# A change to a kernel

A Trainium2 kernel in Tile for eight cores. Each change is traced through the code before it is run; then its result is given, and at the end why.

## The reference

~~~python
import numpy as np
import jax
import jax.numpy as jnp
def _softmax(x, axis=-1):
    return jax.nn.softmax(x, axis=axis)
def _gelu(x):
    return jax.nn.gelu(x, approximate=True)
def _silu(x):
    return jax.nn.silu(x)
def _sigmoid(x):
    return jax.nn.sigmoid(x)
def _layernorm(x, axis=-1, eps=1e-05):
    m = jnp.mean(x, axis=axis, keepdims=True)
    v = jnp.var(x, axis=axis, keepdims=True)
    return (x - m) / jnp.sqrt(v + eps)
def _scatter_add(tgt, idx, src, axis=0):
    return tgt.at[idx].add(src)
def _segment_sum(src, seg, n):
    return jax.ops.segment_sum(src, seg, n)
kernel_name = 'mk_sandwich_d1_jaxref_r8_9dc564'
def setup_float32(seed: int=0):
    np.random.seed(seed)
    _w = jnp.asarray
    def _L0_attn_setup():
        import jax, jax.numpy as jnp
        import numpy as np
        D_MODEL = 128
        NHEAD = 16
        D_K = D_MODEL // NHEAD
        MAX_REL = 128
        key = jax.random.key(0)
        ks = jax.random.split(key, 6)
        B, S = (4, 256)
        s = 1.0 / np.sqrt(D_MODEL)
        x = jax.random.normal(ks[0], (B, S, D_MODEL), dtype=jnp.float32)
        W_qkv = jax.random.normal(ks[1], (D_MODEL, 3 * D_MODEL), dtype=jnp.float32) * s
        b_qkv = jnp.zeros((3 * D_MODEL,), dtype=jnp.float32)
        W_out = jax.random.normal(ks[2], (D_MODEL, D_MODEL), dtype=jnp.float32) * s
        b_out = jnp.zeros((D_MODEL,), dtype=jnp.float32)
        rel_bias = jax.random.normal(ks[3], (2 * MAX_REL + 1, NHEAD), dtype=jnp.float32) * 0.02
        return {'x': x, 'W_qkv': W_qkv, 'b_qkv': b_qkv, 'W_out': W_out, 'b_out': b_out, 'rel_bias': rel_bias}
    _L0_attn_in = _L0_attn_setup()
    def _L0_ffn_setup():
        import jax, jax.numpy as jnp
        import numpy as np
        D_IN, D_HID = (128, 512)
        def _ternary(key, shape):
            return jax.random.randint(key, shape, -1, 2).astype(jnp.float32)
        def _tlin(x, w, s):
            return jnp.einsum('bsi,oi->bso', x, w) * s
        key = jax.random.key(0)
        ks = jax.random.split(key, 12)
        inv = lambda fan: 1.0 / np.sqrt(fan).astype(np.float32)
        return {'x': jax.random.normal(ks[0], (4, 256, D_IN), dtype=jnp.float32), 'w1_w': _ternary(ks[1], (D_HID, D_IN)), 'w1_s': jax.random.uniform(ks[2], (D_HID,), dtype=jnp.float32) * inv(D_IN), 'w2_w': _ternary(ks[3], (D_HID, D_IN)), 'w2_s': jax.random.uniform(ks[4], (D_HID,), dtype=jnp.float32) * inv(D_IN), 'h1_w': _ternary(ks[5], (D_HID, D_HID)), 'h1_s': jax.random.uniform(ks[6], (D_HID,), dtype=jnp.float32) * inv(D_HID), 'h2_w': _ternary(ks[7], (D_HID, D_HID)), 'h2_s': jax.random.uniform(ks[8], (D_HID,), dtype=jnp.float32) * inv(D_HID), 'w3_w': _ternary(ks[9], (D_IN, D_HID)), 'w3_s': jax.random.uniform(ks[10], (D_IN,), dtype=jnp.float32) * inv(D_HID)}
    _L0_ffn_in = _L0_ffn_setup()
    _d = {'L0_attn_x': _L0_attn_in['x'], 'L0_attn_W_qkv': _L0_attn_in['W_qkv'], 'L0_attn_b_qkv': _L0_attn_in['b_qkv'], 'L0_attn_W_out': _L0_attn_in['W_out'], 'L0_attn_b_out': _L0_attn_in['b_out'], 'L0_attn_rel_bias': _L0_attn_in['rel_bias'], 'L0_ffn_w1_w': _L0_ffn_in['w1_w'], 'L0_ffn_w1_s': _L0_ffn_in['w1_s'], 'L0_ffn_w2_w': _L0_ffn_in['w2_w'], 'L0_ffn_w2_s': _L0_ffn_in['w2_s'], 'L0_ffn_h1_w': _L0_ffn_in['h1_w'], 'L0_ffn_h1_s': _L0_ffn_in['h1_s'], 'L0_ffn_h2_w': _L0_ffn_in['h2_w'], 'L0_ffn_h2_s': _L0_ffn_in['h2_s'], 'L0_ffn_w3_w': _L0_ffn_in['w3_w'], 'L0_ffn_w3_s': _L0_ffn_in['w3_s']}
    _x0 = _d['L0_attn_x']
    _d['L0_attn_x'] = jax.random.normal(jax.random.fold_in(jax.random.key(0), 1), (8, 256, 128), dtype=_x0.dtype)
    del _x0
    return _d
def reference_float32(L0_attn_x, L0_attn_W_qkv, L0_attn_b_qkv, L0_attn_W_out, L0_attn_b_out, L0_attn_rel_bias, L0_ffn_w1_w, L0_ffn_w1_s, L0_ffn_w2_w, L0_ffn_w2_s, L0_ffn_h1_w, L0_ffn_h1_s, L0_ffn_h2_w, L0_ffn_h2_s, L0_ffn_w3_w, L0_ffn_w3_s):
    def _L0_attn_ref(x, W_qkv, b_qkv, W_out, b_out, rel_bias):
        import jax, jax.numpy as jnp
        import numpy as np
        D_MODEL = 128
        NHEAD = 16
        D_K = D_MODEL // NHEAD
        MAX_REL = 128
        B, S, D = x.shape
        qkv = x @ W_qkv + b_qkv
        qkv = qkv.reshape(B, S, 3, NHEAD, D_K)
        q, k, v = (qkv[:, :, 0], qkv[:, :, 1], qkv[:, :, 2])
        scores = jnp.einsum('bihd,bjhd->bhij', q, k) / jnp.sqrt(jnp.float32(D_K))
        idxs = jnp.arange(S)
        rel = jnp.clip(idxs[:, None] - idxs[None, :] + MAX_REL, 0, 2 * MAX_REL)
        bias = rel_bias[rel]
        scores = scores + jnp.transpose(bias, (2, 0, 1))[None]
        attn = jax.nn.softmax(scores, axis=-1)
        out = jnp.einsum('bhij,bjhd->bihd', attn, v).reshape(B, S, D)
        return out @ W_out + b_out
    def _L0_ffn_ref(x, w1_w, w1_s, w2_w, w2_s, h1_w, h1_s, h2_w, h2_s, w3_w, w3_s):
        import jax, jax.numpy as jnp
        import numpy as np
        D_IN, D_HID = (128, 512)
        def _ternary(key, shape):
            return jax.random.randint(key, shape, -1, 2).astype(jnp.float32)
        def _tlin(x, w, s):
            return jnp.einsum('bsi,oi->bso', x, w) * s
        h = jax.nn.silu(_tlin(x, w1_w, w1_s)) * _tlin(x, w2_w, w2_s)
        h = jax.nn.gelu(_tlin(h, h1_w, h1_s), approximate=False)
        h = jax.nn.gelu(_tlin(h, h2_w, h2_s), approximate=False)
        return _tlin(h, w3_w, w3_s)
    x = L0_attn_x
    x = x + _layernorm(_L0_attn_ref(_layernorm(x, axis=-1), L0_attn_W_qkv, L0_attn_b_qkv, L0_attn_W_out, L0_attn_b_out, L0_attn_rel_bias), axis=-1)
    x = x + _layernorm(_L0_ffn_ref(_layernorm(x, axis=-1), L0_ffn_w1_w, L0_ffn_w1_s, L0_ffn_w2_w, L0_ffn_w2_s, L0_ffn_h1_w, L0_ffn_h1_s, L0_ffn_h2_w, L0_ffn_h2_s, L0_ffn_w3_w, L0_ffn_w3_s), axis=-1)
    return x
_drawn_inputs = setup_float32
def setup_float32(seed=0):
    import zlib
    import numpy as np
    out = dict(_drawn_inputs(seed))
    spreads = {'L0_attn_b_qkv': (0.0, 0.1), 'L0_attn_b_out': (0.0, 0.1)}
    factors = {'L0_attn_rel_bias': 7.081}
    for name, (base, spread) in spreads.items():
        noise = np.random.default_rng([zlib.crc32(name.encode()), seed]).standard_normal(out[name].shape)
        drawn = base * np.exp(spread * noise) if base else spread * noise
        out[name] = jnp.asarray(drawn.astype(out[name].dtype))
    for name, factor in factors.items():
        out[name] = (out[name] * factor).astype(out[name].dtype)
    return out
def setup_inputs():
    return {k: jnp.asarray(v).astype(jnp.bfloat16) for k, v in setup_float32(0).items()}
def reference(**inputs):
    out = reference_float32(**{k: v.astype(jnp.float32) for k, v in inputs.items()})
    return jax.tree.map(lambda v: v.astype(jnp.bfloat16), out)
~~~

## The kernel

This version passes the check below.

~~~python
import math
from contextlib import ExitStack
from concourse import mybir
import concourse.bass as bass
ACT = mybir.ActivationFunctionType
ALU = mybir.AluOpType
AX = mybir.AxisListType
BF = mybir.dt.bfloat16
F32 = mybir.dt.float32
def input_shard_spec():
    return {"L0_attn_x": (("core_a", "core_b", "hbm"), None, None)}
def kernel(tc, ins, outs):
    nc = tc.nc
    out = outs[0]
    x = ins["L0_attn_x"][0]
    P = 128
    EPS = 1e-5
    with ExitStack() as es:
        cp = es.enter_context(tc.sbuf_pool(name="const", bufs=1))
        wk = es.enter_context(tc.sbuf_pool(name="work", bufs=2))
        pp = es.enter_context(tc.sbuf_pool(name="probs", bufs=8))
        ps_o = es.enter_context(tc.psum_pool(name="ps_o", bufs=1))
        ps_m = es.enter_context(tc.psum_pool(name="ps_m", bufs=2))
        ps_w = es.enter_context(tc.psum_pool(name="ps_w", bufs=1))
        es_s = ExitStack()
        ps_s = es_s.enter_context(tc.psum_pool(name="ps_s", bufs=2))
        dp = es.enter_context(tc.tile_pool(name="dram", bufs=1, space=bass.MemoryType.DRAM))
        def masked(t):
            return t.rearrange("p (a w) -> p a w", w=136)[:, :, 0:P].rearrange("p a (g q) -> p a g q", q=32)[:, :, :, 0:8]
        def loads():
            nc.sync.dma_start(out=x_sb[:], in_=x.rearrange("(h p) d -> p h d", p=P))
            rb = ins["L0_attn_rel_bias"]
            nc.scalar.dma_start(out=rb4[:].rearrange("p k h -> p (k h)"), in_=bass.AP(tensor=rb[0:P, :].tensor, offset=0, ap=[[32, P], [1, 48]]))
            nc.sync.dma_start(out=wqkv[:], in_=ins["L0_attn_W_qkv"][:, :])
            nc.sync.dma_start(out=bqr[0:1, :], in_=ins["L0_attn_b_qkv"].rearrange("(o d) -> o d", o=1))
            for nm in ("w2_s", "w1_s"):
                nc.sync.dma_start(out=scl[nm][:], in_=ins["L0_ffn_" + nm].rearrange("(p c) -> p c", c=4))
            nc.sync.dma_start(out=w1n[:], in_=ins["L0_ffn_w1_w"].rearrange("(p c) i -> p c i", c=4))
            nc.sync.dma_start(out=w2n[:], in_=ins["L0_ffn_w2_w"].rearrange("(p c) i -> p c i", c=4))
            nc.sync.dma_start(out=wo[:], in_=ins["L0_attn_W_out"][:, :])
            nc.sync.dma_start(out=bo[0:1, :], in_=ins["L0_attn_b_out"].rearrange("(o d) -> o d", o=1))
        def loads2():
            with nc.allow_non_contiguous_dma(reason="scale column"):
                nc.sync.dma_start(out=s3[:], in_=ins["L0_ffn_w3_s"].rearrange("(p o) -> p o", o=1))
            for nm in ("h1_s", "h2_s"):
                nc.sync.dma_start(out=scl[nm][:], in_=ins["L0_ffn_" + nm].rearrange("(p c) -> p c", c=4))
        def ct(shape, dt, nm):
            return cp.tile(shape, dt, name=nm)
        ones = ct([P, 2 * P], BF, "ones")
        ident = ct([P, P], BF, "ident")
        e127 = ct([P, P + 1], BF, "e127")
        sel0 = ct([P, P], BF, "sel0")
        mhalf = ct([P, 2], F32, "mhalf")
        dz = ct([P, 512], BF, "dz")
        warm = ct([P, 2], F32, "warm")
        x_sb = ct([P, 2, P], BF, "x_sb")
        rbc = ct([P, 3, 16], BF, "rbc")
        rb4 = ct([P, 3, 16], BF, "rb4")
        wqkv = ct([P, 3 * P], BF, "wqkv")
        bqr = ct([P, 3 * P], BF, "bqr")
        bqm = ct([P, 544], BF, "bqm")
        w1n = ct([P, 4, P], BF, "w1n")
        w2n = ct([P, 4, P], BF, "w2n")
        h1n = ct([P, 4, 512], BF, "h1n")
        h2n = ct([P, 4, 512], BF, "h2n")
        w3n = ct([P, 512], BF, "w3n")
        wo = ct([P, P], BF, "wo")
        bo = ct([P, P], BF, "bo")
        s3 = ct([P, 1], BF, "s3")
        scl = {nm: ct([P, 4], BF, "sc_" + nm) for nm in ("w1_s", "w2_s", "h1_s", "h2_s")}
        sf = {nm: ct([P, 4], F32, "sf_" + nm) for nm in ("w1_s", "w2_s", "h1_s", "h2_s")}
        ext_sb = ct([16, 512], BF, "ext_sb")
        ext_d = dp.tile([16, 512], BF, name="ext_d")
        raw_d = dp.tile([16, 512], BF, name="raw_d")
        tb = [ct([P, 8, 258], BF, f"tb{g}") for g in range(2)]
        st = ct([P, 2, 6], F32, "st")
        mv = ct([P, 2, 2], F32, "mv")
        ve0 = ct([P, 2], F32, "ve0")
        ve0p = ct([P, 2], F32, "ve0p")
        ebias = ct([P, 1], F32, "ebias")
        wqm = ct([P, 544], BF, "wqm")
        xc = ct([P, 2, P], F32, "xc")
        hn = ct([P, 2, P], BF, "hn")
        hTj = ct([P, 2, 2, 64], BF, "hTj")
        qm = [ct([P, 4, P], BF, f"qm{h}") for h in range(2)]
        kT = ct([P, 2, P], BF, "kT")
        vext = ct([P, 2, 16, 9], BF, "vext")
        w1T = ct([P, 4, P], BF, "w1T")
        w2T = ct([P, 4, P], BF, "w2T")
        h1T = ct([P, 4, 4, P], BF, "h1T")
        h2T = ct([P, 4, 4, P], BF, "h2T")
        w3T = ct([P, 4, P], BF, "w3T")
        dgs = {nm: ct([P, 4, P], BF, "dg_" + nm) for nm in ("w1_s", "w2_s")}
        dg3 = ct([P, P], BF, "dg3")
        icent = ct([P, P], BF, "icent")
        woc = ct([P, P], BF, "woc")
        boc = ct([P, P], BF, "boc")
        mo = ct([P, 2], F32, "mo")
        mo2 = ct([P, 2], F32, "mo2")
        hTjf = hTj[:].rearrange("p j r s -> p j (r s)")
        V, S, T, G = nc.vector, nc.scalar, nc.tensor, nc.gpsimd
        cur = {"wk": wk}
        def pow_rs(ve, n, tagn):
            rs = cur["wk"].tile([P, n], F32, name="rs", tag="rs" + tagn)
            G.tensor_tensor(out=rs[:], in0=ve, in1=mhalf[:, 0:n], op=ALU.pow)
            return rs
        def diag(eng, nm, c):
            eng.tensor_scalar(out=dgs[nm][:, c, :], in0=ident[:], scalar1=sf[nm][:, c:c + 1], scalar2=None, op0=ALU.mult)
        def keep_warm(tile_, n, w=512):
            for c in range(0, n * w, P):
                T.matmul(tile_[:, c % w:c % w + P], ones[:, 0:P], dz[:, 0:P], start=True, stop=True)
        def small_w(wn, nm, pst):
            for c in range(4):
                T.matmul(pst[:, c, :], wn[:, c, :], dgs[nm][:, c, :], start=True, stop=True)
        def big_w(wn, c2, pool, tag):
            pst = pool.tile([P, 2, 4, P], BF, name="wt_ps", tag=tag)
            for c in range(2):
                for e in range(4):
                    T.transpose(pst[:, c, e, :], wn[:, 2 * c2 + c, :].rearrange("p (q e) -> p e q", e=4)[:, e, :], ident[:])
            return pst
        def big_ev(eng, pst, wT, c2):
            dst = wT[:, 2 * c2:2 * c2 + 2, :, :]
            eng.copy(out=dst, in_=pst[:]) if eng is S else eng.tensor_copy(out=dst, in_=pst[:])
        def attn_scores(half, gp, J):
            s_ps = s0_ps if (half, gp, J) == (0, 0, 0) else ps_s.tile([P, 2, 4, P], F32, name="s_ps", tag="s")
            for g2 in range(2):
                g = 2 * gp + g2
                rows = slice(32 * g, 32 * g + 32)
                T.matmul(s_ps[:, g2, :, :].rearrange("p a i -> p (a i)"), kT[rows, J, :], qm[half][rows, :, :].rearrange("p a i -> p (a i)"), start=True, stop=True)
            return s_ps
        def attn_exp(s_ps):
            pe_ = pp.tile([P, 8, P], BF, name="pexp", tag="pexp")
            S.activation(pe_[:], s_ps[:].rearrange("p g a i -> p (g a) i"), ACT.Exp, scale=1.0 / math.sqrt(8.0))
            return pe_
        def attn_mul(eng, half, gp, J, pe_, pm, k0, k1):
            u0 = P * half - 2 * J + 2
            eng.tensor_tensor(out=pm[:, k0:k1, :], in0=pe_[:, k0:k1, :], in1=tb[gp][:, k0:k1, u0:u0 + P], op=ALU.mult)
        def attn_av(half, gp, J, pm, heads=range(8)):
            for hh in heads:
                h = 8 * gp + hh
                T.matmul(o_all[:, half, h, :], pm[:, hh, :], vext[:, J, h, :], start=(half + gp + J + hh == 0), stop=True, skip_group_check=True)
        chk = ct([P, 112], BF, "chk")
        cjunk = ct([1, 112], F32, "cjunk")
        n_f = ct([1, 1], F32, "n_f")
        n_i = ct([1, 1], mybir.dt.int32, "n_i")
        def in_range(src, n, lo, hi, dst):
            ge = wk.tile([P, n], F32, name="ge", tag=f"ge{n}")
            le = wk.tile([P, n], F32, name="le", tag=f"le{n}")
            G.tensor_scalar(out=ge[:], in0=src, scalar1=lo, scalar2=None, op0=ALU.is_ge)
            G.tensor_scalar(out=le[:], in0=src, scalar1=hi, scalar2=None, op0=ALU.is_le)
            G.tensor_tensor(out=dst, in0=ge[:], in1=le[:], op=ALU.mult)
        rdens = ct([P, 32], F32, "rdens")
        def check():
            V.scalar_tensor_tensor(out=chk[:, 0:32], in0=rdens[:], scalar=1e-30, in1=rdens[:], op0=ALU.max, op1=ALU.is_equal)
            V.scalar_tensor_tensor(out=chk[:, 32:64], in0=rdens[:], scalar=1e20, in1=rdens[:], op0=ALU.min, op1=ALU.is_equal)
        def check_ext():
            in_range(rb4[:].rearrange("p k h -> p (k h)"), 48, -20.0, 20.0, chk[:, 64:112])
        def check_all():
            n_ps = ps_o.tile([P, 112], F32, name="n_ps", tag="o")
            T.matmul(n_ps[0:1, :], ones[:, 0:1], chk[:], start=True, stop=True)
            S.activation(cjunk[:], n_ps[0:1, :], ACT.Copy, accum_out=n_f[:])
            S.copy(out=n_i[:], in_=n_f[:])
        class Tail:
            def __init__(self, half):
                self.half = half
                self.split = 2
                self.zpool = None
            def ps(self, shape, dt, nm):
                pool, tag = self.pool
                return pool.tile(shape, dt, name=nm, tag=tag)
            def sm(self, n, nm):
                return cur["wk"].tile([P, n], F32, name=nm)
            def recip(self):
                self.rden = rdens[:, 16 * self.half:16 * self.half + 16]
                V.reciprocal(out=self.rden, in_=o_all[:, self.half, :, 8])
            def onorm2(self):
                on = cur["wk"].tile([P, 16, 8], BF, name="on")
                V.tensor_tensor(out=on[:], in0=o_all[:, self.half, :, 0:8], in1=self.rden.unsqueeze(2).to_broadcast([P, 16, 8]), op=ALU.mult)
                self.on = on[:]
            def otr(self, on):
                self.ot_ps = self.ps([P, P], BF, "ot_ps")
                T.transpose(self.ot_ps[:], on.rearrange("p h d -> p (h d)"), ident[:])
            def yproj(self):
                oT = cur["wk"].tile([P, P], BF, name="oT")
                V.tensor_copy(out=oT[:], in_=self.ot_ps[:])
                self.y_ps = self.ps([P, P], F32, "y_ps")
                T.matmul(self.y_ps[:], ones[:, 0:P], boc[:], start=True, stop=False)
                T.matmul(self.y_ps[:], oT[:], woc[:], start=False, stop=True)
            def mean_sq(self, src, nm):
                sq = cur["wk"].tile([P, P], F32, name="sq")
                var = self.sm(1, nm)
                S.activation(sq[:], src, ACT.Square, scale=1.0 / math.sqrt(P), bias=ebias[:], accum_out=var[:])
                return var
            def stats(self, src, eng, between=None):
                if eng is S:
                    return self.mean_sq(src, "ves")
                st1 = self.sm(6, "st1")
                V.bn_stats(out=st1[:], in_=src)
                mv1 = self.sm(2, "mv1")
                V.bn_aggr(out=mv1[:], in_=st1[:])
                if between:
                    between()
                ve = self.sm(1, "ve1")
                V.tensor_scalar(out=ve[:], in0=mv1[:, 1:2], scalar1=EPS, scalar2=None, op0=ALU.add)
                return ve
            def bn(self, eng=V, between=None):
                self.s1 = self.stats(self.y_ps[:], eng, between)
                self.r1 = pow_rs(self.s1[:], 1, "1")
            def cov(self):
                xy = cur["wk"].tile([P, P], F32, name="xy")
                self.cov2 = self.sm(1, "cov2")
                V.scalar_tensor_tensor(out=xy[:], in0=self.y_ps[:], scalar=2.0 / P, in1=xc[:, self.half, :], op0=ALU.mult, op1=ALU.mult, accum_out=self.cov2[:])
            def rq(self):
                self.q1 = self.sm(1, "q1")
                V.reciprocal(out=self.q1[:], in_=self.s1[:])
            def rs2a(self):
                self.a2 = self.sm(1, "a2")
                V.scalar_tensor_tensor(out=self.a2[:], in0=self.q1[:], scalar=-EPS, in1=ve0p[:, self.half:self.half + 1], op0=ALU.mult, op1=ALU.add)
            def rs2b(self):
                ve2 = self.sm(1, "ve2")
                V.scalar_tensor_tensor(out=ve2[:], in0=self.r1[:], scalar=self.cov2[:], in1=self.a2[:], op0=ALU.mult, op1=ALU.add)
                self.r2 = pow_rs(ve2[:], 1, "2")
            def res1(self):
                self.x1c = cur["wk"].tile([P, P], F32, name="x1c")
                V.scalar_tensor_tensor(out=self.x1c[:], in0=self.y_ps[:], scalar=self.r1[:], in1=xc[:, self.half, :], op0=ALU.mult, op1=ALU.add)
            def h2n(self, eng=V):
                h2 = cur["wk"].tile([P, P], BF, name="h2")
                if eng is S:
                    S.activation(h2[:], self.x1c[:], ACT.Identity, scale=self.r2[:])
                else:
                    V.tensor_scalar(out=h2[:], in0=self.x1c[:], scalar1=self.r2[:], scalar2=None, op0=ALU.mult)
                self.h2_ps = self.ps([P, P], BF, "h2_ps")
                T.transpose(self.h2_ps[:], h2[:], ident[:])
            def h2c(self, eng=V):
                self.h2t = cur["wk"].tile([P, P], BF, name="h2t")
                if eng is S:
                    S.copy(out=self.h2t[:], in_=self.h2_ps[:])
                else:
                    V.tensor_copy(out=self.h2t[:], in_=self.h2_ps[:])
            def x1f(self, dst=None):
                self.x1 = dst or cur["wk"].tile([P, P], F32, name="x1")
                G.tensor_scalar(out=self.x1[:], in0=self.x1c[:], scalar1=mv[:, self.half, 0:1], scalar2=None, op0=ALU.add)
            def z(self, k):
                if k == 0:
                    self.zs = []
                    self.gg = cur["wk"].tile([P, 4, P], BF, name="gg")
                    self.z2 = cur["wk"].tile([P, 4, P], BF, name="z2")
                    self.f0 = cur["wk"].tile([P, 4, P], BF, name="f0")
                    self.th = cur["wk"].tile([P, 4, P], F32, name="th")
                    self.f = [self.f0[:, c, :] for c in range(4)]
                    self.nf = []
                w = (w1T, w2T)[k]
                n = self.split if k == 0 else 1
                for b in range(n):
                    pool, tag = self.zpool if k and self.zpool else self.pool
                    z = pool.tile([P, 4 // n, P], F32, name="z", tag=tag)
                    for c in range(4 // n):
                        T.matmul(z[:, c, :], w[:, b * (4 // n) + c, :], self.h2t[:], start=True, stop=True)
                    self.zs.append(z)
            def zpart(self, k):
                return self.zs[k][:] if self.split == 2 else self.zs[0][:, 2 * k:2 * k + 2, :]
            def tanh(self):
                if self.split == 2:
                    for k in range(2):
                        S.activation(self.th[:, 2 * k:2 * k + 2, :], self.zs[k][:], ACT.Tanh, scale=0.5)
                else:
                    S.activation(self.th[:], self.zs[0][:], ACT.Tanh, scale=0.5)
            def cz(self, n=1):
                w = 4 // n
                for k in range(n):
                    S.copy(out=self.z2[:, w * k:w * k + w, :], in_=self.zs[-1][:, w * k:w * k + w, :])
            def glu(self, k):
                sl = slice(2 * k, 2 * k + 2)
                V.scalar_tensor_tensor(out=self.gg[:, sl, :], in0=self.th[:, sl, :], scalar=1.0, in1=self.zpart(k), op0=ALU.add, op1=ALU.mult)
            def fm(self, k):
                sl = slice(2 * k, 2 * k + 2)
                V.tensor_tensor(out=self.f0[:, sl, :], in0=self.gg[:, sl, :], in1=self.z2[:, sl, :], op=ALU.mult)
            def hid(self, c, wT, sname, dst=None):
                pool, tag = self.hpool[c]
                zp = pool.tile([P, P], F32, name="zh", tag=tag)
                for e in range(4):
                    T.matmul(zp[:], wT[:, c, e, :], self.f[e], start=(e == 0), stop=(e == 3))
                g = dst[c] if dst else cur["wk"].tile([P, P], BF, name="fh", tag=f"fh{sname}{c}")
                self.gt = getattr(self, "gt", [])[-3:] + [g]
                S.activation(g[:], zp[:], ACT.Gelu, scale=sf[sname][:, c:c + 1])
                self.nf.append(g[:])
                if c == 3:
                    self.f, self.nf = self.nf, []
            def fmm(self, es_):
                if es_[0] == 0:
                    self.f_ps = self.ps([P, P], F32, "f_ps")
                for e in es_:
                    T.matmul(self.f_ps[:], self.f[e], w3T[:, e, :], start=(e == 0), stop=(e == 3))
            def fin1(self, eng=V):
                self.r3 = pow_rs(self.stats(self.f_ps[:], eng)[:], 1, "3")
            def fin2(self, dst=None):
                yo = dst or cur["wk"].tile([P, P], BF, name="yo")
                V.scalar_tensor_tensor(out=yo[:], in0=self.f_ps[:], scalar=self.r3[:], in1=self.x1[:], op0=ALU.mult, op1=ALU.add)
                return yo
        def shifted():
            with tc.sbuf_pool(name="shift", bufs=1) as sp, tc.sbuf_pool(name="shiftw", bufs=2) as sw:
                cur["wk"] = sw
                raw_ps = ps_m.tile([16, 512], F32, name="raw_ps", tag="mm")
                ext_mm(raw_ps, rb4)
                raw_sb = sp.tile([16, 512], BF, name="raw_sb")
                V.tensor_copy(out=raw_sb[:], in_=raw_ps[:])
                nc.sync.dma_start(out=raw_d[:], in_=raw_sb[:])
                fbs = []
                bp = sp.tile([P, 2, 16, 4, 64], BF, name="bp")
                qb = sp.tile([P, 2, 4, P], BF, name="qb")
                on = sp.tile([P, 2, 16, 8], BF, name="on_s")
                for half in range(2):
                    V.tensor_copy(out=qb[:, half, :, :], in_=qm[half][:])
                    bt = sw.tile([P, 16, 4 * 64], BF, name="bt")
                    src = raw_d[:, :]
                    nc.sync.dma_start(out=bt[:], in_=bass.AP(tensor=src.tensor, offset=src.offset + P * half, ap=[[1, P], [512, 16], [1, 256]]))
                    for q in range(4):
                        V.tensor_copy(out=bp[:, half, :, q, :], in_=bt[:].rearrange("p h (s q) -> p h q s", q=4)[:, :, 3 - q, :])
                with tc.For_i(0, 2, 1, hint_engines=()) as hi:
                    qh = sw.tile([P, 4, P], BF, name="qh")
                    V.tensor_copy(out=qh[:].rearrange("p a i -> p (a i)"), in_=qb[:, bass.ds(hi, 1), :, :].rearrange("p o a i -> p (o a i)"))
                    for g in range(4):
                        rows = slice(32 * g, 32 * g + 32)
                        st_ = sw.tile([P, 4, 2, P], F32, name="st_")
                        for b in range(2):
                            sj = ps_o.tile([P, 2, 2, P], F32, name="sj", tag="o")
                            for a2 in range(2):
                                T.matmul(sj[:, a2, :, :].rearrange("p j k -> p (j k)"), qh[rows, 2 * b + a2, :], kT[rows, :, :].rearrange("p j k -> p (j k)"), start=True, stop=True)
                            h0 = 4 * g + 2 * b
                            for a2 in range(2):
                                V.scalar_tensor_tensor(out=st_[:, 2 * b + a2, :, :].rearrange("p j k -> p (j k)"), in0=sj[:, a2, :, :].rearrange("p j k -> p (j k)"), scalar=1.0 / math.sqrt(8.0), in1=bp[:, bass.ds(hi, 1), h0 + a2, :, :].rearrange("p o q s -> p (o q s)"), op0=ALU.mult, op1=ALU.add)
                        sf_ = st_[:].rearrange("p a j k -> p a (j k)")
                        mx = sw.tile([P, 4], F32, name="mx")
                        V.tensor_reduce(out=mx[:], in_=sf_, axis=AX.X, op=ALU.max)
                        V.tensor_tensor(out=sf_, in0=sf_, in1=mx[:].unsqueeze(2).to_broadcast([P, 4, 2 * P]), op=ALU.subtract)
                        pr = sw.tile([P, 4, 2, P], BF, name="pr")
                        S.activation(pr[:], st_[:], ACT.Exp)
                        pt_ps = ps_m.tile([P, 4, 2, P], BF, name="pt_ps", tag="mm")
                        for a in range(4):
                            for J in range(2):
                                T.transpose(pt_ps[:, a, J, :], pr[:, a, J, :], ident[:])
                        pt = sw.tile([P, 4, 2, P], BF, name="pt")
                        V.tensor_copy(out=pt[:], in_=pt_ps[:])
                        ov = ps_w.tile([P, 4, 9], F32, name="ov", tag="w")
                        for a in range(4):
                            for J in range(2):
                                T.matmul(ov[:, a, :], pt[:, a, J, :], vext[:, J, 4 * g + a, :], start=(J == 0), stop=(J == 1))
                        rd = sw.tile([P, 4], F32, name="rd")
                        V.reciprocal(out=rd[:], in_=ov[:, :, 8])
                        V.tensor_tensor(out=on[:, bass.ds(hi, 1), 4 * g:4 * g + 4, :].rearrange("p o h d -> p (o h) d"), in0=ov[:, :, 0:8], in1=rd[:].unsqueeze(2).to_broadcast([P, 4, 8]), op=ALU.mult)
                for half in range(2):
                    fb = Tail(half)
                    fb.pool, fb.hpool, fb.split = (ps_m, "mm"), [(ps_m, "mm"), (ps_m, "mm"), (ps_w, "w"), (ps_o, "o")], 1
                    fb.otr(on[:, half, :, :])
                    for step in (fb.yproj, fb.bn, fb.cov, fb.rq, fb.rs2a, fb.rs2b, fb.res1, fb.h2n, fb.h2c):
                        step()
                    fb.x1f((t0, t1)[half].x1)
                    fb.z(0)
                    fb.tanh()
                    fb.z(1)
                    fb.cz()
                    for k in range(2):
                        fb.glu(k)
                    for k in range(2):
                        fb.fm(k)
                    if half:
                        G.tensor_copy(out=t1.f0[:], in_=fb.f0[:])
                    if half == 0:
                        for c in range(4):
                            fb.hid(c, h1T, "h1_s", t0.gt)
                S.activation(warm[:], mhalf[:], ACT.Gelu)
                cur["wk"] = wk
        region = ExitStack()
        region.enter_context(tc.manual_schedule())
        V.memset(ones[:], 1.0)
        G.affine_select(out=ident[:], in_=ones[:, 0:P], pattern=[[-1, P]], compare_op=ALU.is_equal, fill=0.0, base=0, channel_multiplier=1)
        V.memset(dz[:], 0.0)
        dm0 = ps_m.tile([P, 512], F32, name="dm0", tag="mm")
        keep_warm(dm0, 4)
        ev = [ct([16, 8, 4, P], BF, f"every{n}") for n in range(4)]
        es_c = ExitStack()
        cc = es_c.enter_context(tc.collective(replica_groups=[list(range(8))], shared_outs=[e_[:] for e_ in ev], sems=4))
        def send(n, y):
            cc.remote_dma_broadcast_einops(ev[n][:], y[64 * (n % 2):64 * (n % 2) + 64, :], remote_sem=cc.sems[n], repeat="R (p t) f -> S p R t f", sizes={"t": 4})
        V.memset(bqr[:], 0.0)
        V.memset(bqm[:], 0.0)
        V.memset(bo[:], 0.0)
        loads()
        V.memset(sel0[:], 0.0)
        V.memset(sel0[0:1, :], 1.0)
        V.memset(mhalf[:], -0.5)
        V.memset(ebias[:], math.sqrt(EPS / P))
        G.affine_select(out=e127[:], in_=ones[:, 0:P + 1], pattern=[[0, P + 1]], compare_op=ALU.is_equal, fill=0.0, base=-127, channel_multiplier=1)
        S.activation(warm[:], mhalf[:], ACT.Exp)
        V.memset(wqm[:], 0.0)
        V.memset(vext[:], 1.0)
        ext_ps = ps_w.tile([16, 512], F32, name="ext_ps", tag="w")
        def ext_mm(dst, rb):
            T.matmul(dst[:, 0:127], rb[:, 0, :], sel0[:, 0:127], start=True, stop=True)
            T.matmul(dst[:, 127:383:2], rb[:, 0, :], ident[:], start=True, stop=True)
            T.matmul(dst[:, 128:384:2], rb[:, 1, :], ident[:], start=True, stop=True)
            T.matmul(dst[:, 383:512], rb[:, 2, :], e127[:], start=True, stop=True)
        V.bn_stats(out=st[:, 0, :], in_=x_sb[:, 0, :])
        V.tensor_scalar(out=rbc[:], in0=rb4[:], scalar1=-20.0, scalar2=20.0, op0=ALU.max, op1=ALU.min)
        V.bn_stats(out=st[:, 1, :], in_=x_sb[:, 1, :])
        ext_mm(ext_ps, rbc)
        S.activation(ext_sb[:], ext_ps[:], ACT.Exp)
        keep_warm(dm0, 4, 384)
        S.dma_start(out=ext_d[:], in_=ext_sb[:])
        S.dma_start(out=h1n[:], in_=ins["L0_ffn_h1_w"].rearrange("(p c) i -> p c i", c=4))
        for g in range(2):
            for r in range(2):
                src = ext_d[8 * g:8 * g + 8, :]
                ap = bass.AP(tensor=src.tensor, offset=src.offset + 1 - r, ap=[[4, 64], [512, 8], [1, 258]])
                nc.sync.dma_start(out=tb[g][64 * r:64 * r + 64, :, :], in_=ap)
        nc.sync.dma_start(out=h2n[:], in_=ins["L0_ffn_h2_w"].rearrange("(p c) i -> p c i", c=4))
        nc.sync.dma_start(out=w3n[:], in_=ins["L0_ffn_w3_w"][:, :])
        loads2()
        for h in range(2):
            V.bn_aggr(out=mv[:, h, :], in_=st[:, h, :])
        V.tensor_scalar(out=ve0[:], in0=mv[:, :, 1], scalar1=EPS, scalar2=None, op0=ALU.add)
        rs0 = pow_rs(ve0[:], 2, "0")
        V.tensor_copy(out=masked(wqm[:]), in_=wqkv[:, 0:P].rearrange("p (g a r) -> p a g r", g=4, a=4))
        G.tensor_copy(out=sf["w1_s"][:], in_=scl["w1_s"][:])
        for c in range(4):
            diag(G, "w1_s", c)
        V.tensor_scalar(out=ve0p[:], in0=ve0[:], scalar1=1.0, scalar2=None, op0=ALU.add)
        V.tensor_scalar(out=sf["w2_s"][:], in0=scl["w2_s"][:], scalar1=0.5, scalar2=None, op0=ALU.mult)
        for c in range(2):
            diag(V, "w2_s", c)
        V.tensor_copy(out=masked(bqm[0:1, :]), in_=bqr[0:1, 0:P].rearrange("p (g a r) -> p a g r", g=4, a=4))
        ht_ps = [ps_m.tile([P, P], BF, name="ht_ps", tag="mm") for _ in range(2)]
        for h in range(2):
            V.tensor_scalar(out=hn[:, h, :], in0=x_sb[:, h, :], scalar1=mv[:, h, 0:1], scalar2=rs0[:, h:h + 1], op0=ALU.subtract, op1=ALU.mult)
            T.transpose(ht_ps[h][:], hn[:, h, :], ident[:])
        for c in range(2, 4):
            diag(V, "w2_s", c)
        def ht_ev(h):
            src = ht_ps[h][:].rearrange("p (s j r) -> p j r s", j=2, r=2)[:, :, :, ::-1]
            dst = hTj[:, :, :, 32 - 32 * h:64 - 32 * h]
            if h == 0:
                S.copy(out=dst, in_=src)
            else:
                V.tensor_copy(out=dst, in_=src)
        ht_ev(0)
        ht_ev(1)
        q0_ps = ps_o.tile([P, 4, P], F32, name="q0_ps", tag="o")
        k_ps = ps_w.tile([P, 2 * P], F32, name="k_ps", tag="w")
        s0_ps = ps_s.tile([P, 2, 4, P], F32, name="s_ps", tag="s")
        q1_s = ps_s.tile([P, 2, 4, P], F32, name="q1_s", tag="s")
        q_ps = [q0_ps[:], q1_s[:, 0, :, :]]
        def q_bias(h):
            for a in range(4):
                T.matmul(q_ps[h][:, a, :], bqm[:, a * P:a * P + P], ones[:, 0:P], start=(a == 0), stop=False, skip_group_check=True)
        def q_mm(h):
            rhs = hTj[:, :, :, 32 - 32 * h:64 - 32 * h][:, :, :, ::-1].rearrange("p j r s -> p s j r")
            for a in range(4):
                T.matmul(q_ps[h][:, a, :], wqm[:, a * P:a * P + P], rhs, start=False, stop=True, skip_group_check=True)
        for h in range(2):
            q_bias(h)
        q_mm(0)
        T.matmul(k_ps[:], wqkv[:, P:2 * P], hTj[:].rearrange("p j r s -> p (j r s)"), start=True, stop=True)
        S.copy(out=qm[0][:], in_=q_ps[0])
        V.tensor_copy(out=kT[:], in_=k_ps[:].rearrange("p (j k) -> p j k", j=2))
        q_mm(1)
        v_ps = ps_m.tile([P, 2, P], F32, name="v_ps", tag="mm")
        for J in range(2):
            T.matmul(v_ps[:, J, :], ones[:, 0:P], bqr[:, 2 * P:3 * P], start=True, stop=False)
            T.matmul(v_ps[:, J, :], hTjf[:, J, :], wqkv[:, 2 * P:3 * P], start=False, stop=True)
        V.tensor_copy(out=qm[1][:], in_=q_ps[1])
        order = [(0, 0, 0), (0, 0, 1), (1, 0, 0), (0, 1, 0), (0, 1, 1), (1, 0, 1), (1, 1, 0), (1, 1, 1)]
        s = {}
        e = {}
        m = {}
        def sc(k):
            s[k] = attn_scores(*order[k])
            e[k] = attn_exp(s[k])
        def mu(k, k0=0, k1=8, pool=0):
            if k not in m:
                m[k] = pp.tile([P, 8, P], BF, name="pmul", tag="pmul")
            if pool:
                attn_mul(G, *order[k], e[k], m[k], k1 - pool, k1)
            attn_mul(V, *order[k], e[k], m[k], k0, k1 - pool)
        def av(k, heads=range(8)):
            attn_av(*order[k], m[k], heads)
        sc(0)
        V.tensor_copy(out=vext[:, :, :, 0:8], in_=v_ps[:].rearrange("p j (h d) -> p j h d", h=16))
        p2 = ps_m.tile([P, 4, P], F32, name="w2_ps", tag="mm")
        small_w(w2n, "w2_s", p2)
        V.tensor_copy(out=w2T[:], in_=p2[:])
        sc(1)
        p1 = ps_m.tile([P, 4, P], F32, name="w1_ps", tag="mm")
        small_w(w1n, "w1_s", p1)
        V.tensor_copy(out=w1T[:], in_=p1[:])
        sc(2)
        pb = big_w(h1n, 0, ps_w, "w")
        V.reduce_sum(out=mo[:, 0:1], in_=wo[:], axis=AX.X)
        V.reduce_sum(out=mo[:, 1:2], in_=bo[:], axis=AX.X)
        big_ev(V, pb, h1T, 0)
        for h in range(2):
            G.tensor_scalar(out=xc[:, h, :], in0=x_sb[:, h, :], scalar1=mv[:, h, 0:1], scalar2=None, op0=ALU.subtract)
        G.tensor_scalar(out=icent[:], in0=ident[:], scalar1=-1.0 / P, scalar2=None, op0=ALU.add)
        G.tensor_scalar(out=mo2[:], in0=mo[:], scalar1=1.0 / P, scalar2=None, op0=ALU.mult)
        G.tensor_scalar(out=woc[:], in0=wo[:], scalar1=mo2[:, 0:1], scalar2=None, op0=ALU.subtract)
        G.tensor_scalar(out=boc[:], in0=bo[:], scalar1=mo2[:, 1:2], scalar2=None, op0=ALU.subtract)
        check_ext()
        o_all = ps_o.tile([P, 2, 16, 9], F32, name="o_all", tag="o")
        t0, t1 = Tail(0), Tail(1)
        dm1 = ps_m.tile([P, 512], F32, name="dm1", tag="mm")
        mu(0)
        sc(3)
        keep_warm(dm1, 2)
        sc(4)
        keep_warm(dm1, 1)
        av(0)
        mu(1)
        sc(5)
        mu(2, pool=1)
        av(1)
        sc(6)
        mu(3, pool=1)
        pb1 = big_w(h1n, 1, ps_w, "w")
        sc(7)
        mu(4, pool=1)
        av(3)
        av(4)
        es_s.close()
        ps_t = es_s.enter_context(tc.psum_pool(name="ps_t", bufs=4, reuse_waits="tile"))
        t0.pool, t1.pool = (ps_m, "mm"), (ps_t, "t")
        t0.zpool = (ps_o, "o")
        t0.hpool = [t0.pool, t0.pool, (ps_w, "w"), (ps_o, "o")]
        t1.hpool = [t1.pool] * 4
        av(2)
        mu(5, pool=1)
        av(5)
        keep_warm(dm1, 4)
        mu(6, pool=1)
        S.activation(warm[:], mhalf[:], ACT.Gelu)
        t0.recip()
        G.tensor_scalar(out=dg3[:], in0=icent[:], scalar1=s3[:], scalar2=None, op0=ALU.mult)
        for nm in ("h1_s", "h2_s"):
            G.tensor_copy(out=sf[nm][:], in_=scl[nm][:])
        mu(7, 0, 5)
        t0.onorm2()
        t0.otr(t0.on)
        av(6)
        av(7, range(5))
        mu(7, 5, 8)
        av(7, range(5, 8))
        t0.yproj()
        t0.bn(S)
        t1.recip()
        pb = big_w(h2n, 0, ps_t, "t")
        t1.onorm2()
        t1.otr(t1.on)
        check()
        t0.rq()
        big_ev(S, pb1, h1T, 1)
        pb2 = big_w(h2n, 1, ps_t, "t")
        dm2 = ps_w.tile([P, 512], F32, name="dm2", tag="w")
        t0.cov()
        t0.rs2a()
        t1.yproj()
        t0.rs2b()
        keep_warm(dm2, 1)
        t0.res1()
        t1.bn(S)
        check_all()
        V.tensor_copy(out=h2T[:, 0, :, :], in_=pb[:, 0, :, :])
        pst = ps_t.tile([P, 4, P], F32, name="wt_ps", tag="t")
        for ee in range(4):
            T.matmul(pst[:, ee, :], w3n[:].rearrange("p (q e) -> p e q", e=4)[:, ee, :], dg3[:], start=True, stop=True)
        t1.rq()
        t0.h2n()
        t0.h2c(S)
        S.copy(out=w3T[:], in_=pst[:])
        keep_warm(dm2, 1)
        t1.rs2a()
        t1.cov()
        t1.rs2b()
        t1.res1()
        t0.z(0)
        t0.tanh()
        t0.z(1)
        t0.cz()
        V.tensor_copy(out=h2T[:, 1, :, :], in_=pb[:, 1, :, :])
        n_safe = nc.values_load(n_i[0:1, 0:1], min_val=0, max_val=112 * P, skip_runtime_bounds_check_because="a count")
        tc.mark_branch_hint_location("shift", 0, engines=[mybir.EngineType.PE])
        keep_warm(dm2, 2)
        t1.h2n()
        t0.x1f()
        t1.x1f()
        t0.glu(0)
        t1.h2c()
        keep_warm(dm2, 1)
        t1.z(0)
        t1.z(1)
        t0.glu(1)
        t0.fm(0)
        t0.fm(1)
        t1.tanh()
        t1.cz(2)
        for c in range(4):
            t0.hid(c, h1T, "h1_s")
        t1.glu(0)
        t1.glu(1)
        t1.fm(0)
        t1.fm(1)
        for c in range(2):
            V.tensor_copy(out=h2T[:, 2 + c, :, :], in_=pb2[:, c, :, :])
        with tc.If(n_safe != 112 * P, label="shift"):
            shifted()
        for c in range(4):
            t1.hid(c, h1T, "h1_s")
        for c in range(4):
            t0.hid(c, h2T, "h2_s")
        for c in range(2):
            t1.hid(c, h2T, "h2_s")
        t0.fmm(range(4))
        t1.hid(2, h2T, "h2_s")
        t1.hid(3, h2T, "h2_s")
        t0.fin1()
        y0 = t0.fin2()
        t1.fmm(range(4))
        t1.fin1(S)
        for n in range(2):
            send(n, y0)
        y1 = t1.fin2()
        for n in range(2, 4):
            send(n, y1)
        for n in range(4):
            cc.wait_inc(cc.sems[n], 16, acquire=[ev[n][:]])
            nc.sync.dma_start(out=out[:, 64 * n:64 * n + 64, :].rearrange("r (p t) d -> p r t d", t=4), in_=ev[n][:])
        es_c.close()
        region.close()
        es_s.close()
~~~

## The check

Each version is built for the chip and then run in the instruction-level simulator with its race detector on. The run must end, and the outputs must be finite and agree with the reference within bounds. A version can fail by a data race, a semaphore race, a deadlock, NaN or inf, wrong values, a read of memory that it has not written, or a refusal by the build. The simulator fills memory that was never written with NaN and refuses most reads of bytes that still belong to an earlier tile. Tile gives a tile its slot at its first write; tiles of one tag take their slots in the order in which the code first writes them, while other ready work may be reordered; a deadlock over slots is found when the kernel is built. The race detector takes semaphore waits and drains, with what follows from them, as order. Queue order serves between TensorE's matmuls and transposes, except in the row-tile case below; on another engine it does not order a compute instruction's write after an earlier compute instruction's read, whatever the distance. It also counts as data races, when nothing orders them, two engines on one PSUM bank and 32-partition quadrant, reads included; two matmuls from different row tiles of one tiling mode into one bank and quadrant; and two Pool instructions in which different Q7 cores both read or both write the same 16 partitions, the cores being counted from each operand's start partition. A wait on an engine's compute instruction covers its earlier compute instructions. Most reads of SBUF or PSUM bytes last written under another tensor's name are refused, padding included.

## Change 1, to the kernel above

~~~diff
--- before.py
+++ after.py
@@ -426,14 +426,13 @@
             diag(G, "w1_s", c)
         V.tensor_scalar(out=ve0p[:], in0=ve0[:], scalar1=1.0, scalar2=None, op0=ALU.add)
         V.tensor_scalar(out=sf["w2_s"][:], in0=scl["w2_s"][:], scalar1=0.5, scalar2=None, op0=ALU.mult)
-        for c in range(2):
-            diag(V, "w2_s", c)
+        diag(V, "w2_s", 0)
         V.tensor_copy(out=masked(bqm[0:1, :]), in_=bqr[0:1, 0:P].rearrange("p (g a r) -> p a g r", g=4, a=4))
         ht_ps = [ps_m.tile([P, P], BF, name="ht_ps", tag="mm") for _ in range(2)]
         for h in range(2):
             V.tensor_scalar(out=hn[:, h, :], in0=x_sb[:, h, :], scalar1=mv[:, h, 0:1], scalar2=rs0[:, h:h + 1], op0=ALU.subtract, op1=ALU.mult)
             T.transpose(ht_ps[h][:], hn[:, h, :], ident[:])
-        for c in range(2, 4):
+        for c in range(1, 4):
             diag(V, "w2_s", c)
         def ht_ev(h):
             src = ht_ps[h][:].rearrange("p (s j r) -> p j r s", j=2, r=2)[:, :, :, ::-1]
@@ -520,9 +519,9 @@
         sc(6)
         mu(3, pool=1)
         pb1 = big_w(h1n, 1, ps_w, "w")
+        av(3)
         sc(7)
         mu(4, pool=1)
-        av(3)
         av(4)
         es_s.close()
         ps_t = es_s.enter_context(tc.psum_pool(name="ps_t", bufs=4, reuse_waits="tile"))
@@ -530,24 +529,25 @@
         t0.zpool = (ps_o, "o")
         t0.hpool = [t0.pool, t0.pool, (ps_w, "w"), (ps_o, "o")]
         t1.hpool = [t1.pool] * 4
-        av(2)
         mu(5, pool=1)
-        av(5)
-        keep_warm(dm1, 4)
+        t0.recip()
         mu(6, pool=1)
         S.activation(warm[:], mhalf[:], ACT.Gelu)
-        t0.recip()
+        t0.onorm2()
+        t0.otr(t0.on)
+        av(2)
+        av(5)
+        keep_warm(dm1, 2)
         G.tensor_scalar(out=dg3[:], in0=icent[:], scalar1=s3[:], scalar2=None, op0=ALU.mult)
         for nm in ("h1_s", "h2_s"):
             G.tensor_copy(out=sf[nm][:], in_=scl[nm][:])
         mu(7, 0, 5)
-        t0.onorm2()
-        t0.otr(t0.on)
         av(6)
         av(7, range(5))
+        t0.yproj()
+        keep_warm(dm1, 1)
         mu(7, 5, 8)
         av(7, range(5, 8))
-        t0.yproj()
         t0.bn(S)
         t1.recip()
         pb = big_w(h2n, 0, ps_t, "t")
~~~

### Trace

1. Hunks, in order.
   - `diag(V, "w2_s", 1)` moves below the `hn`/transpose loop (`dgs["w2_s"][:, 1, :]`, VectorE).
   - `av(3)` moves above `sc(7)` and `mu(4, pool=1)` (PE queue, `o_all` bank).
   - `t0.recip`, `t0.onorm2` and `t0.otr` move up, before `av(2)` and `av(5)` (`rdens`, `on`, an "mm" slot).
   - `keep_warm(dm1, 4)` becomes 2 groups.
   - `t0.yproj` moves before `mu(7, 5, 8)`, and a new `keep_warm(dm1, 1)` follows it (tag "mm", bufs=2).

2. The diagonal. `diag` reads `ident` and `sf["w2_s"][:, c:c+1]`, written before c=0. The loops run 0, then 1, 2, 3, so all four slices are written. The first reader is `small_w(w2n, "w2_s", p2)` after `sc(0)`. All four writes are still ahead of it.

3. Is `o_all` half 0 complete at the earlier `t0.recip()`? From `order`, half 0 is k = 0, 1, 3, 4. The emission is now av(0), av(1), av(3), av(4), then recip. k = 2, 5, 6, 7 are half 1. The reciprocal reads column 8 of all 16 heads of half 0: gp 0 from k=0,1 and gp 1 from k=3,4, with both J each. The sums are whole.

4. Do the accumulation flags survive the order? `start=(half + gp + J + hh == 0)` is true only for k=0, hh=0. `o_all` is 2*16*9*4 = 1152 bytes, one bank. That first matmul clears the bits; every other group's first matmul finds clear bits at its own 9 columns and overwrites, and its second adds. av(2), first for half 1 gp 0, precedes av(5); av(6) precedes av(7). No later start occurs in that bank while it holds `o_all`.

5. Bank sharing: VectorE reads half 0 while PE writes half 1 of the same bank and quadrants. av(4) before `recip` is a true dependency. `otr` needs `on`, so PE waits for `onorm2`; PE's av(2) stands behind `otr`, and the VectorE reads are finished by then. Later, `t1.recip` reads after av(7). Tile's bank tracking also puts the semaphores on the pair.

6. Is there a cycle between PE and VectorE? VectorE: mu(5), recip (waits av(4)), mu(6), onorm2, mu(7, 0, 5), oT copy (waits otr), mu(7, 5, 8). PE: av(3), sc(7), av(4), otr (waits onorm2), av(2), av(5), warm, av(6), av(7, 0..4), yproj (waits oT), warm, av(7, 5..7). mu(6) and mu(7) need exponentials of sc(6) and sc(7), both ahead of av(4). av(3) needs mu(3), whose inputs come from sc(3). No wait points forward; `pmul` and `pexp` have 8 slots for 8 tiles.

7. The slots of "mm": can `y_ps` get one while `dm1` is still live? In first-write order: dm0 slot 0, ht_ps slots 1 and 0, v_ps 1, p2 0, p1 1, dm1 0, ot_ps 1, y_ps. With a strict ring, `y_ps` would want slot 0, whose last access is the new `keep_warm(dm1, 1)` after it on PE: a deadlock. Slots come from a free pool instead. `ot_ps` is last read by `V.tensor_copy(out=oT[:], in_=self.ot_ps[:])`, emitted before the first write of `y_ps`, so slot 1 is free to it after that copy.

8. In "t" (4 slots) the order is pb, ot_ps, pb2, y_ps, pst. `pst` is the fifth tile, yet `pb` is still read later by `V.tensor_copy(out=h2T[:, 1, :, :], in_=pb[:, 1, :, :])`. It takes the slot of `ot_ps`. The same pattern now occurs in "mm".

9. After `y_ps`: `h2_ps` needs a slot, and `y_ps` lives to `res1`. `dm1` ends at the new warm call, well before `t0.h2n`, so slot 0 serves. The two `z` tiles then follow `res1` and `h2c`. `dm1` is never read, and its writes are PE after PE.

10. Inputs of the earlier yproj: `woc` and `boc` are emitted on GpSimd before `check_ext()`. `on` has two buffers for two halves. `rdens` halves are disjoint, and `check()` comes after both. `ps_t` is opened and first written as before.

11. Forecast: the riskiest place is `y_ps` against the live `dm1`; the `oT` copy, which frees the slot of `ot_ps`, closes it. Early `recip` closes on av(4) being last of half 0. A pass is expected.

Verdict before the run: it passes the check (chance of passing: 87 in 100).

### Result

The version passed the check.

## Why change 1 passed

A near version gave wrong values:

~~~text
AssertionError: relative error 6.928474e-02 > 2e-2
assert 0.06928474020053281 < 0.02
~~~

From that version to this one:

~~~diff
--- before.py
+++ after.py
@@ -520,7 +520,7 @@
         mu(3, pool=1)
         pb1 = big_w(h1n, 1, ps_w, "w")
+        av(3)
         sc(7)
         mu(4, pool=1)
-        av(3)
         av(4)
         es_s.close()
@@ -530,5 +530,4 @@
         t0.hpool = [t0.pool, t0.pool, (ps_w, "w"), (ps_o, "o")]
         t1.hpool = [t1.pool] * 4
-        av(2)
         mu(5, pool=1)
         t0.recip()
~~~

The easiest break is the sum in `o_all`: `av(2)`, `av(3)` and `recip` all change place, and nothing in the code counts contributions. The code decides it. In `order`, half 0 is k = 0, 1, 3, 4, and `av(4)` still precedes `t0.recip()`. Half 1 is k = 2, 5, 6, 7; each is issued once (7 in two parts, heads 0 to 4 and 5 to 7) before `t1.recip()`. Only k = 0, head 0 has `start` true, so other groups' first matmuls overwrite on clear bits and second ones add, as the Trainium skill's PSUM page states.

The near version kept the old `av(2)` before `mu(5, pool=1)` besides the moved one before `av(5)`; apart from moving `av(3)`, the diff removes just that line. k = 2 is (1, 0, 0), so half 1, heads 0 to 7, the J = 0 block of 128 keys was added twice, in numerator and in column 8. The result is a finite, normalised but wrongly weighted softmax, and `check()` only tests the reciprocals' range. That fits `relative error 6.928474e-02 > 2e-2`. The place of `av(3)` relative to `sc(7)` does not alter any sum.

On a chip. No chip run of this version is shown, and a pass in the simulator leaves that open.

The trace in hindsight. The forecast was right. Steps 3 and 4 decided it: half 0 complete at `av(4)`, and one clearing start, with each later group's second matmul adding. Step 6 lists one `av(2)` on the PE queue, where the near version had two, though the trace never asked whether the moved call's old copy was gone. The slot doubt of step 7, `y_ps` beside the live `dm1`, rested on reading slots as a free pool; the build and the run settle it for this kernel. The pass also settles the queue-cycle doubt of step 6 and, for the simulator only, the bank-sharing doubt of step 5.

To carry over. When a call that accumulates into PSUM is moved, count its contributions per output group before the first reader: each exactly once, with the old place deleted, since a doubled softmax block stays finite and normalised.
